# A change to a kernel

A Trainium2 kernel in raw Bass. Each change is traced through the code before it is run; then its result is given, and at the end why.

## The inputs

From the reference program:

~~~python
kernel_name = 'mk_adj_preln_d1_adj_1024_ce7db2'
_drawn_inputs = setup_inputs
def setup_inputs(seed: int = 0):
    np.random.seed(seed)
    _w = jnp.asarray
    def _rec_inputs():
        import jax
        import jax.numpy as jnp
        _gk = jax.random.key(seed)
        x = -0.0003929 + 0.9999 * jax.random.normal(jax.random.fold_in(_gk, 1), (32, 512, 1024), jnp.float32)
        _w = (1.0 + jnp.arange(512, dtype=jnp.float32)) ** -0.5
        _w = _w / _w.mean()
        _pij = jnp.clip(0.0078125 * _w[:, None] * _w[None, :], 0.0, 1.0)
        _a = jax.random.uniform(jax.random.fold_in(_gk, 2), (512, 512)) < _pij
        _a = jnp.logical_or(_a, jnp.swapaxes(_a, -1, -2))
        _a = jnp.logical_or(_a, jnp.eye(512, dtype=bool))
        _af = _a.astype(jnp.float32)
        _af = _af * jax.random.uniform(jax.random.fold_in(_gk, 3), (512, 512), jnp.float32, 0.05, 0.198159)
        adj = _af
        return x, adj
    x, adj = _rec_inputs()
    def _L0_gnn_setup():
        import jax, jax.numpy as jnp
        import numpy as np
        NEG_SLOPE = 0.01
        key = jax.random.key(seed)
        k1, k2, k3, k4, k5 = jax.random.split(key, 5)
        B, C, N, O = (32, 512, 1024, 512)
        x = jax.random.normal(k1, (B, C, N), dtype=jnp.float32)
        wq = jax.random.normal(k2, (C,), dtype=jnp.float32) * (1.0 / np.sqrt(C))
        wk = jax.random.normal(k3, (C,), dtype=jnp.float32) * (1.0 / np.sqrt(C))
        wm = jax.random.normal(k4, (O, C), dtype=jnp.float32) * (1.0 / np.sqrt(C))
        bm = jax.random.normal(k5, (O,), dtype=jnp.float32) * 0.01
        return {'x': x, 'wq': wq, 'wk': wk, 'wm': wm, 'bm': bm}
    _L0_gnn_all = _L0_gnn_setup()
    _L0_gnn_in = {k: v for k, v in _L0_gnn_all.items() if k in ('wq', 'wk', 'bm', )}
    del _L0_gnn_all
    return {
        "x": x,
        "adj": adj,
        "L0_gnn_wq": _L0_gnn_in["wq"],
        "L0_gnn_wk": _L0_gnn_in["wk"],
        "L0_gnn_bm": _L0_gnn_in["bm"],
    }
def setup_inputs(seed=0):
    import zlib
    import numpy as np
    out = dict(_drawn_inputs(seed))
    spreads = {}
    factors = {'L0_gnn_wq': 8.0, 'L0_gnn_wk': 8.0, 'L0_gnn_bm': 6.631}
    for name, (base, spread) in spreads.items():
        noise = np.random.default_rng([zlib.crc32(name.encode()), seed]).standard_normal(out[name].shape)
        drawn = base * np.exp(spread * noise) if base else spread * noise
        out[name] = jnp.asarray(drawn.astype(out[name].dtype))
    for name, factor in factors.items():
        out[name] = (out[name] * factor).astype(out[name].dtype)
    return out
~~~

## The kernel

This version passes the check below. Parts that the changes do not touch are left out, as marked.

~~~python
from contextlib import ExitStack
import concourse.bass as bass
from concourse import mybir
F32 = mybir.dt.float32
F16 = mybir.dt.float16
I32 = mybir.dt.int32
ALU = mybir.AluOpType
ACT = mybir.ActivationFunctionType
AX = mybir.AxisListType
P = 128
H_SCALE = 2.0 ** 10
P_SCALE = 2.0 ** 15
# ... lines 13 to 18 left out
def gnn_layer(nc, x, adj, wq, wk, bm, out):
    B, C, N = x.shape
    O = adj.shape[0]
    CT, NT, OT = C // P, N // P, O // P
    HALF = N // 2
# ... lines 24 to 29 stand in the diff
    with ExitStack() as ctx:
        def sb(name, shape, dt=F32):
            return ctx.enter_context(nc.sbuf_tensor(name, shape, dt))
        def bank(name):
            return ctx.enter_context(nc.psum_tensor(name, [P, 512], F32))
        def sem(name):
            return ctx.enter_context(nc.semaphore(name))
        xs = sb("xs", [P, CT, N])
        h_hi = sb("h_hi", [P, 2, CT, N], F16)
        h_lo = sb("h_lo", [P, 2, CT, N], F16)
        h32 = sb("h32", [P, 2, N])
        v_hi = sb("v_hi", [P, 2, NT, O], F16)
        v_lo = sb("v_lo", [P, 2, NT, O], F16)
        p_hi = sb("p_hi", [P, 2, NT, HALF], F16)
        p_lo = sb("p_lo", [P, 2, NT, HALF], F16)
        ab_row = sb("ab_row", [P, 2, N])
        den_row = sb("den_row", [P, 2, N])
        den_out = sb("den_out", [P, N])
        y = sb("y", [P, 2, HALF])
        res = sb("res", [P, U, HALF])
# ... lines 50 to 56 stand in the diff
        unscale_q = sb("unscale_q", [P, 2])
        wqk_row = den_out[:, :].rearrange("p (i c) -> p i c", i=2)
        x_second = res[:, :, :].rearrange("p (c h) n -> p c (h n)", h=2)
# ... lines 60 to 67 left out
        var_eps = sb("var_eps", [P, CT])
        rstd = sb("rstd", [P, CT])
        half_y2 = sb("half_y2", [P, CT])
# ... lines 71 to 96 stand in the diff
        s_x = [sem(f"x_loaded_{c}") for c in range(CT)]
        s_x1 = [sem(f"x1_loaded_{c}") for c in range(CT)]
        s_xr = [sem(f"x_residual_loaded_{k}") for k in range(U)]
        s_id = sem("identity_ready")
        s_abs = sem("abs_sums")
        s_su = sem("scaling_chain")
        s_wqk = sem("wqk_ready")
        s_wm = sem("wm_scaled")
        s_wt = sem("wmT_transposed")
        s_wh = sem("wmT_hi_ready")
        s_wl = sem("wmT_lo_ready")
        s_ln = sem("ln_chain")
        s_hhi = sem("h_hi_ready")
        s_h32 = sem("h32_ready")
        s_hlo = sem("h_split")
        s_qk = sem("qk_done")
        s_qc = sem("q_chain")
        s_qmT = sem("qmax_spread")
        s_exp = sem("exponentials")
        s_dw = sem("den_rows_written")
        s_dr = sem("den_rows_loaded")
# ... lines 118 to 124 stand in the diff
        s_plo = sem("p_lo_ready")
        s_v = sem("v_psum_done")
        s_vhi = sem("v_hi_ready")
        s_vlo = [sem(f"v_split_{i}") for i in range(2)]
        s_acc = sem("unit_accumulated")
        s_y = [sem(f"relu_done_{i}") for i in range(2)]
        s_add = sem("unit_finished")
        s_st = [sem(f"stored_{k}") for k in range(U)]
        def nxt(b, by=1):
            j = b[1] + by
            return (b[0] + j // 2, j % 2)
        def at(b, batch):
            return isinstance(b[0], int) and b == batch
        def cnt(b, per, n):
            return b[0] * (2 * per) + (b[1] * per + n)
        def wait(eng, semaphore, value):
            if not (isinstance(value, int) and value <= 0):
# ... lines 142 to 148 stand in the diff
        block = ctx.enter_context(nc.Block())
        @block.sync
        def _(sp):
            def channels(b, c):
                return x[b[0] * 2 + b[1], c * P:(c + 1) * P, :]
            def load_x(b, c):
                wait(sp, s_h32, cnt(b, CT, c + 1 - CT))
                sp.dma_start(xs[:, c, :], channels(b, c)).then_inc(s_x[c], 16)
            def tile_of(tensor, b, k):
                hf, ot = divmod(k, OT)
                return tensor[b[0] * 2 + b[1], ot * P:(ot + 1) * P, hf * HALF:(hf + 1) * HALF]
            def load_residual(b, k):
                wait(sp, s_st[k], cnt(b, 16, 0))
                sp.dma_start(res[:, k, :], tile_of(x, b, k)).then_inc(s_xr[k], 16)
            def store(b, k):
                sp.wait_ge(s_add, cnt(b, U, k + 1))
                sp.dma_start(tile_of(out, b, k), res[:, k, :]).then_inc(s_st[k], 16)
            def write_den_rows(b):
                sp.wait_ge(s_exp, cnt(b, 2, 1))
                with nc.allow_non_contiguous_dma(reason="8 floats per partition and row"):
                    sp.dma_start(den_dram.rearrange("r p t -> p r t"), cols[:, b[1], 0:2, :]).then_inc(s_dw, 16)
            def load_den_rows(b):
                sp.wait_ge(s_dw, cnt(b, 16, 16))
# ... lines 172 to 184 stand in the diff
            for c in range(CT):
                sp.dma_start(x_second[:, c, :], channels(second, c)).then_inc(s_x1[c], 16)
            write_den_rows(first)
            load_den_rows(first)
            for c in range(CT):
                sp.dma_start(xs[:, c, :], channels((1, 0), c)).then_inc(s_x[c], 16)
# ... lines 191 to 209 stand in the diff
                    load_residual(nxt(b), U - 1)
                if two:
                    write_den_rows(nxt(b, 2))
                    load_den_rows(nxt(b, 2))
            period((0, 0), True, True, True)
            period((0, 1), True, True, True)
            with sp.Fori(1, PAIRS - 1) as i:
# ... lines 217 to 222 left out
            for k in range(U):
                sp.wait_ge(s_st[k], 16 * B)
        @block.tensor
        def _(pe):
            def transposed_weights():
                pe.wait_ge(s_id, 2)
                for ot in range(OT):
                    pe.wait_ge(s_wm, ot + 1)
                    for ct in range(CT):
                        mm = pe.transpose(wmT_ps[ct][:, ot * P:(ot + 1) * P],
                                          wm_nat[:, ot, ct * P:(ct + 1) * P], ident[:, :])
                        if ot == OT - 1:
# ... lines 235 to 252 stand in the diff
                    wait(pe, s_y[nt % 2], cnt(b, U // 2, (nt + MIX) // 2 + 1 - U))
                else:
                    pe.wait_ge(s_vlo[nt % 2], cnt(b, NT // 2, (nt - MIX) // 2 + 1))
                ps, nodes = mix[nt % MIX], slice(nt * P, (nt + 1) * P)
                for ct in range(CT):
                    hi, lo = h_hi[:, b[1], ct, nodes], h_lo[:, b[1], ct, nodes]
                    pe.matmul(ps[:, :], hi, wmT_hi[:, ct, :], start=(ct == 0), stop=False)
                    pe.matmul(ps[:, :], hi, wmT_lo[:, ct, :], start=False, stop=False)
                    mm = pe.matmul(ps[:, :], lo, wmT_hi[:, ct, :], start=False, stop=(ct == CT - 1))
                mm.then_inc(s_v, 1)
            def unit(b, k, one):
                hf, ot = divmod(k, OT)
                if k >= MIX:
                    pe.wait_ge(s_y[k % 2], cnt(b, U // 2, (k - MIX) // 2 + 1))
                elif one:
                    pe.wait_ge(s_vlo[k % 2], cnt(nxt(b), NT // 2, (k + MIX) // 2 + 1))
                else:
# ... lines 270 to 275 stand in the diff
                        pe.wait_ge(s_plo, cnt(b, G, NT * hf + nt + 1))
                    pe.matmul(ps[:, :], v_hi[:, b[1], nt, chans], p_hi[:, hf, nt, :], start=(nt == 0), stop=False)
                    pe.matmul(ps[:, :], v_hi[:, b[1], nt, chans], p_lo[:, hf, nt, :], start=False, stop=False)
# ... lines 279 to 295 stand in the diff
            def period(b, one, two):
                for k in range(U):
                    unit(b, k, one)
# ... lines 299 to 306 stand in the diff
                v_tile(first, nt)
# ... lines 308 to 316 stand in the diff
            with pe.Fori(1, PAIRS) as i:
                period((i, 0), True, True)
                period((i, 1), True, True)
# ... lines 320 to 322 left out
        def _(act):
            def load_weights():
                for i, w in enumerate((wq, wk)):
                    act.dma_start(wqk_row[:, i, :], w.partition_broadcast(P)).then_inc(s_wr, 16)
                act.dma_start(wm_nat[:, :, :], adj.rearrange("(t p) c -> p t c", p=P)).then_inc(s_w, 16)
                with nc.allow_non_contiguous_dma(reason="512 weights and biases, once"):
# ... lines 329 to 340 left out
            def weights_upper():
                for ct in range(CT):
                    act.wait_ge(s_wt, ct + 1)
                    act.activation(wmT_hi[:, ct, :], wmT_ps[ct][:, :], ACT.Copy).then_inc(s_wh, 1)
            def h_upper(b, ct):
                if ct == 0:
                    act.wait_ge(s_ln, cnt(b, LN_OPS, LN_OPS))
                    wait(act, s_v, cnt(b, NT, -NT))
# ... lines 349 to 372 stand in the diff
                               scale=cols[:, b[1], 1, nt:nt + 1]).then_inc(s_lk, 1)
            def p_upper(b, t):
                hf, nt = divmod(t, NT)
                act.wait_ge(s_p, cnt(b, G, t + 1))
                if nt == 0:
                    wait(act, s_acc, cnt(b, U, OT * (hf + 1) - U))
                act.activation(p_hi[:, hf, nt, :], ring[t % RING][:, :], ACT.Copy, scale=P_SCALE).then_inc(s_phi, 1)
            def v_upper(b, nt):
                act.wait_ge(s_v, cnt(b, NT, nt + 1))
                act.activation(v_hi[:, b[1], nt, :], mix[nt % MIX][:, :], ACT.Copy,
                               scale=1.0 / H_SCALE).then_inc(s_vhi, 1)
            def relu(b, k):
                hf, ot = divmod(k, OT)
                act.wait_ge(s_acc, cnt(b, U, k + 1))
# ... lines 387 to 448 stand in the diff
                period((i, 0), True, True)
                period((i, 1), True, True)
            period((PAIRS, 0), True, False)
            period((PAIRS, 1), False, False)
        @block.vector
        def _(dve):
            def scaled_weights():
                n = [0]
                def link(ins):
                    n[0] += 1
                    ins.then_inc(s_su, 1)
                    dve.wait_ge(s_su, n[0])
                dve.wait_ge(s_abs, OT + 2)
                dve.wait_ge(s_wv, 16 * 3)
                link(dve.tensor_scalar(rows[:, :], rows[:, :], 1e-25, 1e30, ALU.max, ALU.min))
                link(dve.tensor_scalar(pow2[:, :].bitcast(I32), rows[:, :].bitcast(I32), 0x7F800000, None,
                                       ALU.bitwise_and))
                link(dve.reciprocal(inv2[:, :], pow2[:, :]))
                for i in range(2):
                    dve.tensor_scalar(wqk_col[:, i, :], wqk_col[:, i, :], inv2[:, OT + i:OT + i + 1], Q_BITS,
                                      ALU.mult, ALU.mult).then_inc(s_su, 1)
                dve.tensor_scalar(unscale_o[:, :], pow2[:, 0:OT], 1.0 / (V_BITS * P_SCALE), None,
                                  ALU.mult).then_inc(s_su, 1)
                dve.tensor_scalar(unscale_q[:, :], pow2[:, OT:OT + 2], 1.0 / (Q_BITS * H_SCALE), None,
# ... lines 473 to 481 stand in the diff
                    dve.tensor_tensor(wmT_lo[:, ct, :], wmT_ps[ct][:, :], wmT_hi[:, ct, :],
                                      ALU.subtract).then_inc(s_wl, 1)
            def statistics(b, ct):
                if at(b, second):
                    src = x_second
                    dve.wait_ge(s_x1[ct], 16)
                else:
                    src = xs
                    dve.wait_ge(s_x[ct], 16 if at(b, first) else cnt(b, 16, 0))
                for s in range(2):
                    ins = dve.bn_stats(stats[:, ct, s, :], src[:, ct, s * HALF:(s + 1) * HALF])
                if ct == CT - 1:
                    ins.then_inc(s_ln, 1)
            def normaliser(b):
                n = [1]
                def link(ins):
                    ins.then_inc(s_ln, 1)
                    n[0] += 1
                    dve.wait_ge(s_ln, cnt(b, LN_OPS, n[0]))
                dve.wait_ge(s_ln, cnt(b, LN_OPS, 1))
                dve.memset(half_y2[:, :], 0.0)
                for ct in range(CT):
                    ins = dve.bn_aggr(moments[:, ct, :], stats[:, ct, :, :].rearrange("p s j -> p (s j)"))
                link(ins)
                link(dve.tensor_scalar(var_eps[:, :], moments[:, :, 1], EPS, None, ALU.add))
                link(dve.tensor_scalar(rstd[:, :].bitcast(I32), var_eps[:, :].bitcast(I32), -0.5, float(0x5F3759DF),
                                       ALU.mult, ALU.add))
                for _ in range(NEWTON):
                    link(dve.scalar_tensor_tensor(out=half_y2[:, :], in0=rstd[:, :], scalar=-0.5, in1=rstd[:, :],
                                                  op0=ALU.mult, op1=ALU.mult))
                    link(dve.tensor_tensor(t_y[:, :], half_y2[:, :], var_eps[:, :], ALU.mult))
                    link(dve.scalar_tensor_tensor(out=rstd[:, :], in0=t_y[:, :], scalar=1.5, in1=rstd[:, :],
                                                  op0=ALU.add, op1=ALU.mult))
                link(dve.tensor_scalar(ln_scale[:, b[1], :], rstd[:, :], H_SCALE, None, ALU.mult))
                dve.scalar_tensor_tensor(out=ln_shift[:, b[1], :], in0=moments[:, :, 0], scalar=-H_SCALE,
                                         in1=rstd[:, :], op0=ALU.mult, op1=ALU.mult).then_inc(s_ln, 1)
                assert n[0] + 1 == LN_OPS
            def h_full_first(ct):
                dve.wait_ge(s_ln, LN_OPS)
                wait(dve, s_hlo, ct - 1)
                dve.tensor_scalar(h32[:, ct % 2, :], xs[:, ct, :], ln_scale[:, 0, ct:ct + 1],
                                  ln_shift[:, 0, ct:ct + 1], ALU.mult, ALU.add).then_inc(s_h32, 1)
            def h_lower_first(ct):
                dve.wait_ge(s_hhi, ct + 1)
# ... lines 526 to 534 stand in the diff
                dve.tensor_tensor(h_lo[:, b[1], ct, :], h32[:, ct % 2, :], h_hi[:, b[1], ct, :],
                                  ALU.subtract).then_inc(s_hlo, 1)
# ... lines 537 to 554 stand in the diff
                dve.tensor_scalar(logs[:, 2, :], qk[:, 1, :], qmax[:, 0:1], RATIO_CAP, ALU.add,
                                  ALU.min).then_inc(s_qc, 1)
            def denominator(b, nt):
                if nt == 0:
                    dve.wait_ge(s_exp, cnt(b, 2, 2))
                    dve.wait_ge(s_dr, cnt(b, 16, 16))
                for part in range(DEN_PARTS):
                    done = nt * DEN_PARTS + part
                    nodes = slice(part * DEN_LEN, (part + 1) * DEN_LEN)
                    if done >= DEN_PARTS:
                        dve.wait_ge(s_dn, cnt(b, D_OPS, done + 1 - DEN_PARTS))
                    dve.scalar_tensor_tensor(out=den_out[:, nodes], in0=den_row[:, 0, nodes],
                                             scalar=cols[:, b[1], 2, nt:nt + 1], in1=den_row[:, 1, nodes],
                                             op0=ALU.mult, op1=ALU.max,
                                             accum_out=den_part[:, part, nt:nt + 1]).then_inc(s_dn, 1)
            def row_scales(b):
                dve.wait_ge(s_dn, cnt(b, D_OPS, NT * DEN_PARTS))
                dve.tensor_tensor(den[:, :], den_part[:, 0, :], den_part[:, 1, :], ALU.add).then_inc(s_dn, 1)
                dve.wait_ge(s_dn, cnt(b, D_OPS, D_OPS - 2))
                dve.reciprocal(ab_col[:, 1, :], den[:, :]).then_inc(s_dn, 1)
                dve.wait_ge(s_dn, cnt(b, D_OPS, D_OPS - 1))
# ... lines 576 to 583 stand in the diff
                                         scalar=cols[:, b[1], 0, nt:nt + 1], in1=ring[t % RING][:, :],
                                         op0=ALU.mult, op1=ALU.max).then_inc(s_p, 1)
            def p_lower(b, t):
                hf, nt = divmod(t, NT)
                dve.wait_ge(s_phi, cnt(b, G, t + 1))
                dve.scalar_tensor_tensor(out=p_lo[:, hf, nt, :], in0=ring[t % RING][:, :], scalar=P_SCALE,
                                         in1=p_hi[:, hf, nt, :], op0=ALU.mult, op1=ALU.subtract).then_inc(s_plo, 1)
            def v_lower(b, nt):
                dve.wait_ge(s_vhi, cnt(b, NT, nt + 1))
# ... lines 593 to 654 stand in the diff
            v_lower(first, 2)
            denominator(first, 1)
            for ct in range(CT):
                h_lower(second, ct)
# ... lines 659 to 674 stand in the diff
                period((i, 0), True, True, True)
                period((i, 1), True, True, True)
            period((PAIRS - 1, 0), True, True, True)
# ... lines 678 to 680 left out
        @block.gpsimd
        def _(pool):
            pool.memset(ident[:, :], 1.0).then_inc(s_id, 1)
# ... lines 684 to 689 stand in the diff
                                   ALU.mult, ALU.mult).then_inc(s_wm, 1)
            def finish(b, k):
                pool.wait_ge(s_xr[k], cnt(b, 16, 16))
                pool.wait_ge(s_y[k % 2], cnt(b, U // 2, k // 2 + 1))
                pool.tensor_tensor(res[:, k, :], res[:, k, :], y[:, k % 2, :], ALU.add).then_inc(s_add, 1)
# ... lines 695 to 721 left out
~~~

## The check

Each version is built for the chip and then run in the instruction-level simulator with its race detector on. The run must end, and the outputs must be finite and agree with the reference within bounds. A version can fail by a data race, a semaphore race, a deadlock, NaN or inf, wrong values, a read of memory that it has not written, or a refusal by the build. The simulator fills memory that was never written with NaN and refuses most reads of bytes that still belong to an earlier tile. The race detector takes semaphore waits and drains, with what follows from them, as order. Queue order serves between TensorE's matmuls and transposes, except in the row-tile case below; on another engine it does not order a compute instruction's write after an earlier compute instruction's read, whatever the distance. It also counts as data races, when nothing orders them, two engines on one PSUM bank and 32-partition quadrant, reads included; two matmuls from different row tiles of one tiling mode into one bank and quadrant; and two Pool instructions in which different Q7 cores both read or both write the same 16 partitions, the cores being counted from each operand's start partition. A wait on an engine's compute instruction covers its earlier compute instructions. Most reads of SBUF or PSUM bytes last written under another tensor's name are refused, padding included.

## Change 1, to the kernel above

~~~diff
--- before.py
+++ after.py
@@ -24,6 +24,9 @@
     U = 2 * OT
     G = 2 * NT
     RING = 3
+    QG = 32
+    NQ = P // QG
+    QN = N // NQ
     MIX = 4
     assert C == O == 512 and HALF == 512 and B % 2 == 0 and B >= 8
     PAIRS = B // 2 - 1
@@ -50,7 +53,9 @@
         wmT_hi = sb("wmT_hi", [P, CT, O], F16)
         wmT_lo = sb("wmT_lo", [P, CT, O], F16)
         wm_nat = sb("wm_nat", [P, OT, C])
-        wqk = sb("wqk", [P, CT, 4], F16)
+        wqk = sb("wqk", [P, CT, QG], F16)
+        select = sb("select", [P, NQ, 2])
+        qk_rows = sb("qk_rows", [P, QN])
         ident = sb("ident", [P, P])
         bias_o = sb("bias_o", [P, OT])
         unscale_o = sb("unscale_o", [P, OT])
@@ -71,26 +76,28 @@
         t_y = sb("t_y", [P, CT])
         ln_scale = sb("ln_scale", [P, 2, CT])
         ln_shift = sb("ln_shift", [P, 2, CT])
-        qk4 = sb("qk4", [P, NT, 4])
         qk = sb("qk", [P, 2, NT])
-        qs = sb("qs", [P, 2, NT])
         qmax_p = sb("qmax_p", [P, 1])
         qmax = sb("qmax", [P, 1])
         logs = sb("logs", [P, 3, NT])
         cols = sb("cols", [P, 2, 3, NT])
         den_part = sb("den_part", [P, 2, NT])
         den = sb("den", [P, NT])
-        ab_col = sb("ab_col", [P, 2, NT])
+        ab_pad = sb("ab_pad", [P, P])
+        ab_col = ab_pad[:, 0:2 * NT].rearrange("p (r t) -> p r t", r=2)
+        ab_t = sb("ab_t", [2 * NT, P])
         den_dram = nc.dram_tensor("den_rows", (2, P, NT), F32, kind="Internal").ap()
         ab_dram = nc.dram_tensor("ab_rows", (2, NT, P), F32, kind="Internal").ap()
         mix = [bank(f"mix{i}") for i in range(MIX)]
         ring = [bank(f"p_ring{i}") for i in range(RING)]
         small = bank("small")
         wmT_ps = mix
-        first_rows = ring + [small]
         assert CT == 4 and NT == 8
-        qk_ps = small[:, 0:4 * NT].rearrange("p (t j) -> p t j", j=4)
-        qmax_ps = small[:, 128:256]
+        assert QN == 2 * P and NT == 2 * NQ
+        rows_ps = small[:, 0:QN]
+        ab_ps = small[:, 0:P]
+        qk_ps = small[:, QN:QN + 2 * NT].rearrange("p (c g i) -> p c g i", c=2, i=2)
+        qmax_ps = small[:, 384:384 + P]
         s_wr = sem("wq_wk_rows_loaded")
         s_wv = sem("wq_wk_bm_columns_loaded")
         s_w = sem("wm_loaded")
@@ -118,7 +125,9 @@
         s_dn = sem("denominator_chain")
         s_aw = sem("ab_rows_written")
         s_ar = sem("ab_rows_loaded")
-        s_a1 = sem("first_ab_rows_spread")
+        s_az = sem("ab_pad_zeroed")
+        s_aT = sem("ab_transposed")
+        s_at = sem("ab_rows_copied")
         s_lk = sem("leak_ready")
         s_p = sem("weight_ready")
         s_phi = sem("p_hi_ready")
@@ -142,7 +151,7 @@
                 eng.wait_ge(semaphore, value)
         first, second = (0, 0), (0, 1)
         LN_OPS = 3 + 3 * NEWTON + 2 + 1
-        Q_OPS = 9
+        Q_OPS = 7
         DEN_PARTS = 2
         DEN_LEN = N // DEN_PARTS
         D_OPS = NT * DEN_PARTS + 3
@@ -172,13 +181,14 @@
                 sp.dma_start(den_row[:, :, :].rearrange("p r n -> p (r n)"),
                              den_dram.rearrange("r p t -> (r p t)").partition_broadcast(P)).then_inc(s_dr, 16)
             def write_ab_rows(b):
-                sp.wait_ge(s_dn, cnt(b, D_OPS, D_OPS))
-                with nc.allow_non_contiguous_dma(reason="2048 floats into node order"):
-                    sp.dma_start(ab_dram.rearrange("r t p -> p r t"), ab_col[:, :, :]).then_inc(s_aw, 16)
+                sp.wait_ge(s_at, cnt(b, 1, 1))
+                sp.dma_start(ab_dram.rearrange("r t p -> (r t) p"), ab_t[:, :]).then_inc(s_aw, 16)
             def load_ab_rows(b):
-                sp.wait_ge(s_aw, cnt(b, 16, 0))
-                sp.dma_start(ab_row[:, :, :].rearrange("p r n -> p (r n)"),
-                             ab_dram.rearrange("r t p -> (r t p)").partition_broadcast(P)).then_inc(s_ar, 16)
+                sp.wait_ge(s_aw, cnt(b, 16, 16))
+                for hf in range(2):
+                    nodes = slice(hf * HALF, (hf + 1) * HALF)
+                    sp.dma_start(ab_row[:, :, nodes],
+                                 ab_dram.rearrange("r t p -> r (t p)")[:, nodes].partition_broadcast(P)).then_inc(s_ar, 16)
             for c in range(CT):
                 sp.dma_start(xs[:, c, :], channels(first, c)).then_inc(s_x[c], 16)
             sp.wait_ge(s_w, 16)
@@ -191,19 +201,20 @@
             for k in range(U):
                 sp.wait_ge(s_h32, CT + k // 2 + 1)
                 load_residual(first, k)
+            write_ab_rows(first)
+            load_ab_rows(first)
             write_den_rows(second)
             load_den_rows(second)
             def period(b, one, two, three):
                 store(b, 0)
                 for k in range(1, U):
+                    if one and k == 4:
+                        write_ab_rows(nxt(b))
+                        load_ab_rows(nxt(b))
                     store(b, k)
                     if one:
                         load_residual(nxt(b), k - 1)
-                        if k == 3:
-                            write_ab_rows(nxt(b))
-                        if k == 4:
-                            load_ab_rows(nxt(b))
-                    if three and k == 6:
+                    if three and k == 4:
                         for c in range(CT):
                             load_x(nxt(b, 3), c)
                 if one:
@@ -235,18 +246,31 @@
                             mm.then_inc(s_wt, 1)
             def project_qk(b):
                 pe.wait_ge(s_hlo, cnt(b, CT, CT))
-                for nt in range(NT):
-                    for ct in range(CT):
-                        for part, hp in enumerate((h_hi, h_lo)):
-                            mm = pe.matmul(qk_ps[:, nt, :], hp[:, b[1], ct, nt * P:(nt + 1) * P], wqk[:, ct, :],
-                                           start=(ct == 0 and part == 0), stop=(ct == CT - 1 and part == 1))
+                if not at(b, second):
+                    wait(pe, s_at, cnt(b, 1, 0))
+                for ct in range(CT):
+                    for part, hp in enumerate((h_hi, h_lo)):
+                        for g in range(NQ):
+                            mm = pe.matmul(rows_ps[g * QG:(g + 1) * QG, :], wqk[:, ct, :],
+                                           hp[:, b[1], ct, g * QN:(g + 1) * QN],
+                                           start=(ct == 0 and part == 0), stop=(ct == CT - 1 and part == 1),
+                                           tile_position=(0, g * QG))
+                mm.then_inc(s_qk, 1)
+            def select_qk(b):
+                pe.wait_ge(s_qc, cnt(b, Q_OPS, 1))
+                for c in range(2):
+                    mm = pe.matmul(qk_ps[:, c, :, :], qk_rows[:, c * P:(c + 1) * P], select[:, :, :],
+                                   start=True, stop=True)
                 mm.then_inc(s_qk, 1)
             def spread_qmax(b):
-                pe.wait_ge(s_qc, cnt(b, Q_OPS, 5))
+                pe.wait_ge(s_qc, cnt(b, Q_OPS, 3))
                 pe.transpose(qmax_ps, qmax_p[:, 0:1].to_broadcast([P, P]), ident[:, :]).then_inc(s_qmT, 1)
+            def transpose_ab(b):
+                if at(b, first):
+                    pe.wait_ge(s_az, 1)
+                pe.wait_ge(s_dn, cnt(b, D_OPS, D_OPS))
+                pe.transpose(ab_ps, ab_pad[:, :], ident[:, :]).then_inc(s_aT, 1)
             def v_tile(b, nt):
-                if nt == 0:
-                    pe.wait_ge(s_hlo, cnt(b, CT, CT))
                 if nt < MIX and at(b, second):
                     pe.wait_ge(s_vlo[nt % 2], (nt + MIX) // 2 + 1)
                 elif nt < MIX:
@@ -270,6 +294,8 @@
                     pe.wait_ge(s_y[k % 2], cnt(b, U // 2, (k + MIX) // 2 + 1 - U // 2))
                 ps, chans = mix[k % MIX], slice(ot * P, (ot + 1) * P)
                 for nt in range(NT):
+                    if one and k == MIX and nt == 4:
+                        transpose_ab(nxt(b))
                     if k == 0 and nt < 2:
                         pe.wait_ge(s_vlo[nt], cnt(b, NT // 2, NT // 2))
                     if ot == 0:
@@ -279,17 +305,11 @@
                     mm = pe.matmul(ps[:, :], v_lo[:, b[1], nt, chans], p_hi[:, hf, nt, :],
                                    start=False, stop=(nt == NT - 1))
                 mm.then_inc(s_acc, 1)
-            def spread_first_ab():
-                pe.wait_ge(s_dn, D_OPS)
-                for r in range(2):
-                    for t in range(NT):
-                        mm = pe.transpose(first_rows[2 * r + t // 4][:, (t % 4) * P:(t % 4 + 1) * P],
-                                          ab_col[:, r, t:t + 1].to_broadcast([P, P]), ident[:, :])
-                mm.then_inc(s_a1, 1)
             def v_phase(b):
+                project_qk(b)
                 for nt in range(NT):
-                    if nt == 1:
-                        project_qk(b)
+                    if nt == 2:
+                        select_qk(b)
                     if nt == 4:
                         spread_qmax(b)
                     v_tile(b, nt)
@@ -299,8 +319,9 @@
                 if two:
                     v_phase(nxt(b, 2))
             transposed_weights()
-            pe.wait_ge(s_wqk, 1)
+            pe.wait_ge(s_wqk, 3)
             project_qk(first)
+            select_qk(first)
             spread_qmax(first)
             pe.wait_ge(s_wl, CT)
             for nt in range(NT):
@@ -308,9 +329,11 @@
             project_qk(second)
             for nt in range(NT):
                 if nt == 1:
+                    select_qk(second)
+                if nt == 2:
                     spread_qmax(second)
-                if nt == 5:
-                    spread_first_ab()
+                if nt == 4:
+                    transpose_ab(first)
                 v_tile(second, nt)
             period((0, 0), True, True)
             period((0, 1), True, True)
@@ -349,24 +372,20 @@
                 src = x_second if at(b, second) else xs
                 act.activation(h_hi[:, b[1], ct, :], src[:, ct, :], ACT.Relu, bias=ln_shift[:, b[1], ct:ct + 1],
                                scale=ln_scale[:, b[1], ct:ct + 1]).then_inc(s_hhi, 1)
-            def normalise(b, ct):
-                h_upper(b, ct)
+            def h_full(b, ct):
                 wait(act, s_hlo, cnt(b, CT, ct - 1))
                 src = x_second if at(b, second) else xs
                 act.activation(h32[:, ct % 2, :], src[:, ct, :], ACT.Relu, bias=ln_shift[:, b[1], ct:ct + 1],
                                scale=ln_scale[:, b[1], ct:ct + 1]).then_inc(s_h32, 1)
-            def copy_first_a(hf):
-                act.wait_ge(s_a1, 1)
-                act.activation(ab_row[:, 0, hf * HALF:(hf + 1) * HALF], first_rows[hf][:, :],
-                               ACT.Copy).then_inc(s_ar, 4)
             def exponentials(b):
                 act.wait_ge(s_qc, cnt(b, Q_OPS, Q_OPS))
                 act.activation(cols[:, b[1], 0:2, :], logs[:, 0:2, :], ACT.Exp).then_inc(s_exp, 1)
                 act.activation(cols[:, b[1], 2, :], logs[:, 2, :], ACT.Exp, scale=1.0 - LEAK).then_inc(s_exp, 1)
             def leak(b, t):
                 hf, nt = divmod(t, NT)
+                if nt == 0:
+                    act.wait_ge(s_ar, cnt(b, 32, 16 * (hf + 1)))
                 if t == 0:
-                    act.wait_ge(s_ar, cnt(b, 16, 16))
                     act.wait_ge(s_exp, cnt(b, 2, 1))
                 wait(act, s_plo, cnt(b, G, t - RING + 1 if t >= RING else 0))
                 act.activation(ring[t % RING][:, :], ab_row[:, 1, hf * HALF:(hf + 1) * HALF], ACT.Copy,
@@ -387,62 +406,76 @@
                 wait(act, s_add, cnt(b, U, k - 1))
                 act.activation(y[:, k % 2, :], mix[k % MIX][:, :], ACT.Relu, bias=bias_o[:, ot:ot + 1],
                                scale=unscale_o[:, ot:ot + 1]).then_inc(s_y[k % 2], 1)
-            def half_0(b, v, first_tile=0):
-                leak(b, 0)
-                leak(b, 1)
-                for nt in range(NT):
-                    if v and nt + first_tile < NT:
-                        v_upper(v, nt + first_tile)
-                    p_upper(b, nt)
-                    if nt < NT - 2:
-                        leak(b, nt + 2)
-                    if v and not first_tile and nt == 5:
-                        exponentials(v)
             def period(b, one, two):
+                h = nxt(b, 2)
                 leak(b, NT)
                 leak(b, NT + 1)
                 for nt in range(NT):
                     p_upper(b, NT + nt)
                     if nt < NT - 2:
                         leak(b, NT + nt + 2)
-                    if nt == 2:
-                        relu(b, 0)
-                    if nt == 4:
-                        relu(b, 1)
-                    if nt == 6:
-                        relu(b, 2)
+                    if two and nt in (0, 3, 7):
+                        h_upper(h, (0, 3, 7).index(nt))
+                    if two and nt in (1, 5):
+                        h_full(h, nt // 4)
+                    if nt in (2, 4, 6):
+                        relu(b, nt // 2 - 1)
+                if two:
+                    h_upper(h, 3)
                 relu(b, 3)
+                if two:
+                    h_full(h, 2)
+                    h_full(h, 3)
                 relu(b, 4)
-                if two:
-                    normalise(nxt(b, 2), 0)
-                    normalise(nxt(b, 2), 1)
-                relu(b, 5)
-                if two:
-                    normalise(nxt(b, 2), 2)
-                    normalise(nxt(b, 2), 3)
-                relu(b, 6)
-                if one and not two:
-                    half_0(nxt(b), None)
+                if one:
+                    n = nxt(b)
+                    leak(n, 0)
+                    leak(n, 1)
+                    for nt in range(NT):
+                        p_upper(n, nt)
+                        if nt < NT - 2:
+                            leak(n, nt + 2)
+                        if nt == 0:
+                            relu(b, 5)
+                        if nt == 4:
+                            relu(b, 6)
+                else:
+                    relu(b, 5)
+                    relu(b, 6)
                 relu(b, 7)
                 if two:
-                    half_0(nxt(b), nxt(b, 2))
+                    for nt in range(NT):
+                        v_upper(h, nt)
+                        if nt == 4:
+                            exponentials(h)
             load_weights()
             absolute_sums()
             for ct in range(CT):
                 h_upper(first, ct)
+            h_full(first, 2)
             weights_upper()
+            h_full(first, 3)
             exponentials(first)
-            for nt in range(CT):
+            for nt in range(3):
                 v_upper(first, nt)
             for ct in range(CT):
-                normalise(second, ct)
-                v_upper(first, CT + ct)
+                h_upper(second, ct)
+                h_full(second, ct)
+                v_upper(first, 3 + ct)
+            v_upper(first, 7)
+            v_upper(second, 0)
+            v_upper(second, 1)
+            v_upper(second, 2)
             exponentials(second)
-            for nt in range(5):
-                v_upper(second, nt)
-            copy_first_a(0)
-            copy_first_a(1)
-            half_0(first, second, 5)
+            v_upper(second, 3)
+            leak(first, 0)
+            leak(first, 1)
+            for nt in range(NT):
+                p_upper(first, nt)
+                if nt < NT - 2:
+                    leak(first, nt + 2)
+                if nt % 2 == 0:
+                    v_upper(second, 4 + nt // 2)
             period((0, 0), True, True)
             period((0, 1), True, True)
             with act.Fori(1, PAIRS) as i:
@@ -473,9 +506,16 @@
                                   ALU.mult).then_inc(s_su, 1)
                 n[0] += 4
                 dve.wait_ge(s_su, n[0])
-                hi = wqk[:, :, :].rearrange("p t (i s) -> p s i t", s=2)
+                link(dve.memset(wqk[:, :, :], 0.0))
+                hi = wqk[:, :, 0:4].rearrange("p t (i s) -> p s i t", s=2)
                 link(dve.tensor_copy(hi[:, 0], wqk_col[:, :, :]))
                 dve.tensor_tensor(hi[:, 1], wqk_col[:, :, :], hi[:, 0], ALU.subtract).then_inc(s_wqk, 1)
+                dve.wait_ge(s_id, 2)
+                pairs = ident[:, :].rearrange("p (g j) -> p g j", g=NQ)[:, :, 0:4].rearrange("p g (i s) -> p s g i", s=2)
+                link(dve.tensor_tensor(select[:, :, :], pairs[:, 0], pairs[:, 1], ALU.add))
+                for i in range(2):
+                    dve.tensor_scalar(select[:, :, i], select[:, :, i], unscale_q[:, i:i + 1], None,
+                                      ALU.mult).then_inc(s_wqk, 1)
             def weights_lower():
                 for ct in range(CT):
                     dve.wait_ge(s_wh, ct + 1)
@@ -526,9 +566,9 @@
                 dve.wait_ge(s_h32, ct + 1)
                 dve.scalar_tensor_tensor(out=h_lo[:, 0, ct, :], in0=h32[:, ct % 2, :], scalar=0.0,
                                          in1=h_hi[:, 0, ct, :], op0=ALU.max, op1=ALU.subtract).then_inc(s_hlo, 1)
-            def copy_first_b(hf):
-                dve.wait_ge(s_a1, 1)
-                dve.tensor_copy(ab_row[:, 1, hf * HALF:(hf + 1) * HALF], first_rows[2 + hf][:, :]).then_inc(s_ar, 4)
+            def copy_ab(b):
+                dve.wait_ge(s_aT, cnt(b, 1, 1))
+                dve.tensor_copy(ab_t[:, :], ab_ps[0:2 * NT, :]).then_inc(s_at, 1)
             def h_lower(b, ct):
                 dve.wait_ge(s_hhi, cnt(b, CT, ct + 1))
                 dve.wait_ge(s_h32, cnt(b, CT, ct + 1))
@@ -537,18 +577,19 @@
             def q_link(b, n, ins):
                 ins.then_inc(s_qc, 1)
                 dve.wait_ge(s_qc, cnt(b, Q_OPS, n))
+            def q_rows(b):
+                dve.wait_ge(s_qk, cnt(b, 2, 1))
+                dve.tensor_copy(qk_rows[:, :], rows_ps).then_inc(s_qc, 1)
             def q_head(b):
-                dve.wait_ge(s_qk, cnt(b, 1, 1))
-                q_link(b, 1, dve.tensor_copy(qk4[:, :, :], qk_ps))
-                parts = qk4[:, :, :].rearrange("p t (i s) -> p s i t", s=2)
-                q_link(b, 2, dve.tensor_tensor(qs[:, :, :], parts[:, 0], parts[:, 1], ALU.add))
+                dve.wait_ge(s_qk, cnt(b, 2, 2))
                 for i in range(2):
-                    q_link(b, 3 + i, dve.tensor_scalar(qk[:, i, :], qs[:, i, :], unscale_q[:, i:i + 1], None,
-                                                       ALU.mult))
+                    ins = dve.tensor_copy(qk[:, i, :].rearrange("p (g c) -> p c g", c=2), qk_ps[:, :, :, i])
+                    if i == 0:
+                        q_link(b, 2, ins)
                 dve.tensor_reduce(qmax_p[:, :], qk[:, 0, :], AX.X, ALU.max).then_inc(s_qc, 1)
             def q_tail(b):
                 dve.wait_ge(s_qmT, cnt(b, 1, 1))
-                q_link(b, 6, dve.tensor_reduce(qmax[:, :], qmax_ps, AX.X, ALU.max))
+                q_link(b, 4, dve.tensor_reduce(qmax[:, :], qmax_ps, AX.X, ALU.max))
                 dve.tensor_scalar(logs[:, 0, :], qk[:, 0, :], qmax[:, 0:1], None, ALU.subtract).then_inc(s_qc, 1)
                 dve.tensor_scalar(logs[:, 1, :], qk[:, 0, :], qmax[:, 0:1], LEAK, ALU.subtract,
                                   ALU.mult).then_inc(s_qc, 1)
@@ -576,8 +617,9 @@
                 dve.tensor_tensor(ab_col[:, 0, :], cols[:, b[1], 2, :], ab_col[:, 1, :], ALU.mult).then_inc(s_dn, 1)
             def weight(b, t):
                 hf, nt = divmod(t, NT)
+                if nt == 0:
+                    dve.wait_ge(s_ar, cnt(b, 32, 16 * (hf + 1)))
                 if t == 0:
-                    dve.wait_ge(s_ar, cnt(b, 16, 16))
                     dve.wait_ge(s_exp, cnt(b, 2, 1))
                 dve.wait_ge(s_lk, cnt(b, G, t + 1))
                 dve.scalar_tensor_tensor(out=ring[t % RING][:, :], in0=ab_row[:, 0, hf * HALF:(hf + 1) * HALF],
@@ -593,62 +635,60 @@
                 dve.scalar_tensor_tensor(out=v_lo[:, b[1], nt, :], in0=mix[nt % MIX][:, :], scalar=1.0 / H_SCALE,
                                          in1=v_hi[:, b[1], nt, :], op0=ALU.mult,
                                          op1=ALU.subtract).then_inc(s_vlo[nt % 2], 1)
-            def half_0(b, v, stats_of, first_tile=0):
+            def half_0(b):
                 weight(b, 0)
                 for nt in range(NT):
                     if nt < NT - 1:
                         weight(b, nt + 1)
-                    if v and nt + first_tile < NT:
-                        v_lower(v, nt + first_tile)
                     p_lower(b, nt)
-                    if v and not first_tile and nt == 1:
-                        q_head(v)
-                    if v and not first_tile and nt == 3:
-                        q_tail(v)
-                    if stats_of and nt >= NT - CT:
-                        statistics(stats_of, nt - NT + CT)
             def period(b, one, two, three):
-                if one and not two:
-                    for nt in range(NT):
-                        denominator(nxt(b), nt)
-                    row_scales(nxt(b))
+                h = nxt(b, 2)
                 weight(b, NT)
                 for nt in range(NT):
                     if nt < NT - 1:
                         weight(b, NT + nt + 1)
-                    if two:
+                    if one:
                         denominator(nxt(b), nt)
                     p_lower(b, NT + nt)
+                if one:
+                    row_scales(nxt(b))
                 if two:
-                    row_scales(nxt(b))
-                    if at(b, first):
-                        for ct in range(CT):
-                            statistics(nxt(b, 2), ct)
-                    normaliser(nxt(b, 2))
-                    for ct in range(CT):
-                        h_lower(nxt(b, 2), ct)
+                    h_lower(h, 0)
+                    h_lower(h, 1)
                 if one:
-                    half_0(nxt(b), nxt(b, 2) if two else None, nxt(b, 3) if three else None)
+                    copy_ab(nxt(b))
+                if two:
+                    h_lower(h, 2)
+                    h_lower(h, 3)
+                if one:
+                    half_0(nxt(b))
+                if two:
+                    q_rows(h)
+                    for nt in range(NT):
+                        v_lower(h, nt)
+                        if nt == 1:
+                            q_head(h)
+                        if nt == 3:
+                            q_tail(h)
+                        if three and 2 <= nt < 2 + CT:
+                            statistics(nxt(b, 3), nt - 2)
+                        if three and nt == 6:
+                            normaliser(nxt(b, 3))
             for ct in range(CT):
                 statistics(first, ct)
             normaliser(first)
             h_full_first(0)
             h_full_first(1)
             scaled_weights()
-            h_lower_first(0)
-            h_lower_first(1)
-            h_full_first(2)
-            h_full_first(3)
-            h_lower_first(2)
-            h_lower_first(3)
+            for ct in range(CT):
+                h_lower_first(ct)
+            q_rows(first)
             weights_lower()
             q_head(first)
             q_tail(first)
-            statistics(second, 0)
-            statistics(second, 1)
+            for ct in range(CT):
+                statistics(second, ct)
             v_lower(first, 0)
-            statistics(second, 2)
-            statistics(second, 3)
             normaliser(second)
             v_lower(first, 1)
             denominator(first, 0)
@@ -659,16 +699,29 @@
                 v_lower(first, 3 + ct)
                 denominator(first, 2 + ct)
             v_lower(first, 7)
+            q_rows(second)
             denominator(first, 6)
             q_head(second)
             denominator(first, 7)
             row_scales(first)
+            v_lower(second, 0)
             q_tail(second)
-            for nt in range(5):
-                v_lower(second, nt)
-            copy_first_b(0)
-            copy_first_b(1)
-            half_0(first, second, None, 5)
+            v_lower(second, 1)
+            statistics((1, 0), 0)
+            v_lower(second, 2)
+            statistics((1, 0), 1)
+            copy_ab(first)
+            v_lower(second, 3)
+            statistics((1, 0), 2)
+            statistics((1, 0), 3)
+            normaliser((1, 0))
+            weight(first, 0)
+            for nt in range(NT):
+                if nt < NT - 1:
+                    weight(first, nt + 1)
+                p_lower(first, nt)
+                if nt % 2 == 0:
+                    v_lower(second, 4 + nt // 2)
             period((0, 0), True, True, True)
             period((0, 1), True, True, True)
             with dve.Fori(1, PAIRS - 1) as i:
@@ -684,6 +737,7 @@
             pool.wait_ge(s_id, 1)
             pool.affine_select(out=ident[:, :], in_=ident[:, :], compare_op=ALU.is_equal, fill=0.0, base=0,
                                pattern=[[-1, P]], channel_multiplier=1).then_inc(s_id, 1)
+            pool.memset(ab_pad[:, :], 0.0).then_inc(s_az, 1)
             pool.wait_ge(s_su, 3)
             for ot in range(OT):
                 pool.tensor_scalar(wm_nat[:, ot, :], wm_nat[:, ot, :], inv2[:, ot:ot + 1], V_BITS,
~~~

### Trace

1. Hunks in order.
   - Constants: QG=32, NQ=4, QN=256.
   - SBUF: `wqk` widens to [P,CT,32]; `select`, `qk_rows`, `ab_pad`, `ab_t` are new; `qk4`, `qs` go; `ab_col` becomes a view of `ab_pad`.
   - PSUM bank `small`: `rows_ps` columns 0..255, `ab_ps` 0..127, `qk_ps` 256..271, `qmax_ps` 384..511.
   - Semaphores: `s_a1` goes; `s_az`, `s_aT`, `s_at` come. `Q_OPS` 9 to 7.
   - SP: ab rows leave from `ab_t`, and the load is two DMAs on `s_ar`.
   - PE: column-tiled `project_qk`, new `select_qk`, `transpose_ab`.
   - ACT: `h_full`, reordered periods. DVE: new `q_rows`, `copy_ab`, reordered periods. Pool: `ab_pad` memset.

2. Space. `wqk` grows 32 to 256 B; `select` 32, `qk_rows` 1024, `ab_pad` 512 in place of 64, `ab_t` 512 are added; `qk4` and `qs` return 192. Growth is about 2.2 KiB. The printed large tensors are: xs 16384, h_hi and h_lo 16384 each, h32 8192, v_hi and v_lo 16384 each, p_hi and p_lo 16384 each, ab_row 8192, den_row 8192, den_out 4096, y 4096, res 16384, wmT pair 8192, wm_nat 8192. The sum is 180224 B, well under about 208 KiB. Room remains.

3. Operand legality of `project_qk`. Stationary `wqk[:, ct, :]` is [128,32] fp16, moving is [128,256] fp16, and the output is 32 partitions from 0/32/64/96 with 256 fp32 columns. `tile_position=(0, g*QG)` agrees with the output start. These are column tiles in one bank but different quadrants, all in row position 0. The PSUM page keeps `first_mm` to the written quadrant, so four interleaved groups do not clear one another. Each group is ct=0..3 by two parts with one start. Columns 4..31 of `wqk` are zero from the new memset, so all 128 output partitions are written.

4. `wqk` writes. `link(memset)` waits, `link(tensor_copy(hi[:,0]))` waits, then the subtract increments `s_wqk`. The rearrange `p t (i s) -> p s i t` gives [P,2,2,CT], with `hi[:, 0]` matching `wqk_col[:, :, :]` of [P,2,CT]. With n=2+..., `n[0] += 4` covers four unlinked increments, and later links continue at +1 each. Does another reader of `s_su` count on the total? Pool waits for 3, still the first three. Lines 473 to 481 are in the diff. Fine.

5. `select`. `pairs` takes `ident` as g blocks of 32, columns 0..3, split (i s): `pairs[:,0]` is [P,4,2]. Row 32g+2i+s has a 1 in column (g,i). After link, two scalings by `unscale_q` write disjoint strides, each incrementing `s_wqk`. PE waits for 3. `unscale_q` was awaited in the four. `ident` is complete at `s_id` 2. The two scalings are in place per instruction, reading what the linked add wrote. Closed.

6. Does `select_qk` compute q and k? `qk_rows[:, c*P:(c+1)*P]` as stationary fp32 [128,128], moving `select` [128,4,2] fp32. out[m,(g,i)] = sum over rows of group g, which is the node g*256+c*128+m. Node tile t = 2g+c. `q_head` copies `qk_ps[:, :, :, i]` ([P,c,g]) into `qk[:, i].rearrange("(g c) -> c g")`: t=2g+c. The layout agrees. Each start clears the bits of the whole bank on all quadrants, but c=0's group is one matmul and its data stay. Finished `rows_ps` data stay too.

7. `small` bank collisions and reuse. Sequence: project (PE, `s_qk` 1), q_rows (DVE waits 1, `s_qc` 1), select (PE waits `s_qc` 1, `s_qk` 2), q_head (DVE waits 2; `s_qc` 2 and 3), spread (PE waits 3), q_tail (waits `s_qmT`, `s_qc` 4). transpose_ab: waits `s_dn` full; then copy_ab reads.
   Is q_tail's `qmax_ps` read (count 4) before `transpose_ab` ordered for that batch? For first: transpose_ab(first) is after spread(second) at nt==4, before `v_tile(second,4)`. What orders q_tail(second)'s DVE read of `qmax_ps` against PE `transpose_ab(first)` writing the same bank? transpose_ab(first) waits `s_dn` D_OPS, met by row_scales(first), which the DVE code places before `v_lower(second,0)` and `q_tail(second)`. So that wait does not cover q_tail(second). PE spread_qmax(second) at nt=2, then v_tile(second,2), v_tile(second,3), then transpose_ab at nt=4. v_tile(second,nt<4) waits `s_vlo[nt%2] >= (nt+4)//2+1`: nt=3 gives `s_vlo[1]>=4`, that is v_lower(first,7), also before q_tail. A bank collision between `qmax_ps` read and `ab_ps` write is therefore open so far.

8. Follow the order on both queues. DVE: ..., v_lower(first,7), q_rows(second), denominator(first,6), q_head(second), denominator(first,7), row_scales(first), v_lower(second,0), q_tail(second). PE: project(second), v0, select, v1, spread, v2, v3, transpose_ab(first). Once `s_dn` reaches D_OPS, DVE still has `v_lower(second, 0)` and then the `tensor_reduce(qmax[:, :], qmax_ps, ...)` to do. PE's only gates on the transpose are `s_az` and `s_dn`. Neither is incremented after q_tail(second), and no wait made by v2 or v3 looks past v_lower(first,7). In the other direction, q_tail waits on `s_qmT`, which the earlier spread raised; it says nothing of the later transpose. ACT's `exponentials(second)` does wait on `Q_OPS`, but PE takes nothing from ACT between spread and the transpose. The pair is unordered both ways.

9. Do they share a bank and quadrants? `ab_ps = small[:, 0:P]` and `qmax_ps = small[:, 384:384 + P]`, 128 partitions each. The columns are disjoint, so no value is overwritten; but the bank and all four quadrants are the same. The Trainium skill's PSUM page says a TensorE write and a VectorE read on one bank and quadrant collide even at disjoint columns, so the guard must be by bank. Before the change the first spread into `small` stood at nt == 5, after v_tile(second,4), whose `s_vlo[0]` wait asks for v_lower(second,0); that stood after q_tail(second). The new order puts v_lower(second,0) before q_tail and moves the transpose to nt == 4, so this chain is lost.

10. Does the steady state share it? transpose_ab(nxt(b)) waits row_scales(nxt(b)), which DVE issues a period after q_tail(nxt(b)). project_qk(h) waits `s_at` at cnt(h,1,0): for (1,0) that is 2 copies, both after earlier q_tails. Only the first transpose is exposed.

11. `ab_pad`: does the Pool memset race row_scales' write of `ab_col`? DVE has no direct wait on `s_az`. The memset precedes Pool's `s_wm` scalings; PE waits `s_wm`, raises `s_wt`, ACT waits it and raises `s_wh`, and weights_lower waits `s_wh` before row_scales(first). That chain orders it. Columns 16..127 stay zero, so the transpose reads only written bytes.

12. `s_ar`: `load_ab_rows` issues two DMAs back to back, both `.then_inc(s_ar, 16)`, and readers wait `cnt(b, 32, 16 * (hf + 1))`. For first, hf=0 asks for 16 of a possible 32. The DMA page says two DMAs in flight on one semaphore can fill the count with a mix, even from one queue, so 16 does not prove that half 0 landed. This is a second suspicion, of the semaphore kind. It is met later: these DMAs wait `s_at`, which copy_ab(first) raises, and copy_ab stands after q_tail(second) on DVE.

13. Remaining reuse. `ab_t` is rewritten by copy_ab(nxt) after `weight(b, NT)` waited for all of `s_ar` for b, which followed `s_aw`; the earlier store from `ab_t` is done. `ab_row` is reloaded after `s_at` of nxt, behind every weight of b, each of which waited for its leak. Both are ordered.

14. Deadlock in the prologue: PE's project_qk(first) needs h_lower_first(3), which needs ACT h_full(first,3) after weights_upper; this needs `s_wt`, which PE issues in transposed_weights first. `h_full_first` supplies h32 0 and 1, ACT 2 and 3; `h_full(first,2)` waits `s_hlo` 1, and h_lower_first(0) itself waits only for `s_hhi` and `s_h32` 1. No cycle there. In a period, SP's write_ab_rows at k=4 waits copy_ab, which PE reaches in unit 4, gated by relu(b,0). It drains.

15. Weighing. The earliest fault is PE's `transpose_ab(first)` writing bank `small` with nothing ordering it against DVE's q_tail(second) read of `qmax_ps` in the same bank and quadrants. It holds on every schedule as an unordered pair. The two-DMA count on `s_ar` comes behind it. The forecast is a data race, of the PSUM bank kind, in the prologue.

Verdict before the run: it fails with a data race (chance of passing: 8 in 100).

### Result

The version failed with a data race.

~~~text
PsumBankConflict: PSUM bank conflict (core 0): PE WRITE(small) and the earlier DVE READ(small) both use PSUM bank 7, partitions 0-31, and nothing orders them: the earlier instruction is DVE instruction #120 and engine PE is only synchronized with DVE instructions through #118.
Prior Instruction I-4193 : DVE TensorReduce wait:S[qmax_spread]>=2 out=[dt.float32@qmax_set:[[1, 128], [1, 1]]] in=[dt.float32@small_set+384:[[512, 128], [1, 128]]] op=AluOpType.max axis=AxisListType.X  update:S[q_chain]++1
Current Instruction I-917 :  PE Matmult wait:S[denominator_chain]>=19 out=[dt.float32@small_set:[[512, 128], [1, 128]]] in=[dt.float32@ident_set:[[128, 128], [1, 128]], dt.float32@ab_pad_set:[[128, 128], [1, 128]]] start_tensor_calc=True stop_tensor_calc=True is_transpose=True tile_size=(128, 128) tile_position=(0, 0)  update:S[ab_transposed]++1
~~~

## Trying a fix

Steps 7 to 9 found this: DVE #120 is `q_tail(second)`'s TensorReduce of `qmax_ps`, while `denominator_chain` >= 19 covers only #118, `row_scales(first)`. `transpose_ab(first)` must also wait for `s_qc` 7+4=11. Step 12's shared `s_ar` needs one semaphore per half.

~~~diff
--- before.py
+++ after.py
@@ -125,5 +125,5 @@
         s_dn = sem("denominator_chain")
         s_aw = sem("ab_rows_written")
-        s_ar = sem("ab_rows_loaded")
+        s_ar = [sem(f"ab_rows_loaded_{i}") for i in range(2)]
         s_az = sem("ab_pad_zeroed")
         s_aT = sem("ab_transposed")
@@ -189,5 +189,5 @@
                     nodes = slice(hf * HALF, (hf + 1) * HALF)
                     sp.dma_start(ab_row[:, :, nodes],
-                                 ab_dram.rearrange("r t p -> r (t p)")[:, nodes].partition_broadcast(P)).then_inc(s_ar, 16)
+                                 ab_dram.rearrange("r t p -> r (t p)")[:, nodes].partition_broadcast(P)).then_inc(s_ar[hf], 16)
             for c in range(CT):
                 sp.dma_start(xs[:, c, :], channels(first, c)).then_inc(s_x[c], 16)
@@ -269,4 +269,5 @@
                 if at(b, first):
                     pe.wait_ge(s_az, 1)
+                    pe.wait_ge(s_qc, cnt(second, Q_OPS, 4))
                 pe.wait_ge(s_dn, cnt(b, D_OPS, D_OPS))
                 pe.transpose(ab_ps, ab_pad[:, :], ident[:, :]).then_inc(s_aT, 1)
@@ -385,5 +386,5 @@
                 hf, nt = divmod(t, NT)
                 if nt == 0:
-                    act.wait_ge(s_ar, cnt(b, 32, 16 * (hf + 1)))
+                    act.wait_ge(s_ar[hf], cnt(b, 16, 16))
                 if t == 0:
                     act.wait_ge(s_exp, cnt(b, 2, 1))
@@ -619,5 +620,5 @@
                 hf, nt = divmod(t, NT)
                 if nt == 0:
-                    dve.wait_ge(s_ar, cnt(b, 32, 16 * (hf + 1)))
+                    dve.wait_ge(s_ar[hf], cnt(b, 16, 16))
                 if t == 0:
                     dve.wait_ge(s_exp, cnt(b, 2, 1))
~~~

The new wait orders the first transpose after the `qmax_ps` read. It cannot close a cycle: `q_tail(second)` needs only `spread_qmax(second)` and `v_tile(second, 0)`, both earlier on PE. Each half of `ab_row` now has its own count of 16 per batch, and the next load follows `copy_ab`, behind both waits. One semaphore is added. A hidden fault in the reordered periods remains the main risk, but a pass is likelier. Chance of passing: 82 in 100.

The patched version passed the check.

The run confirms that the added `s_qc` wait cures the race; the patched version was not run on a chip. It holds the first transpose, and `v_tile(second, 4)` behind it on PE, until the `qmax_ps` read ends; no later transpose takes this wait. The `s_ar` split keeps the two-part load, but no run tested it alone. The forecast's "needs only" is too narrow: `q_tail(second)` also needs `select_qk(second)` and ACT's `v_upper(second, 0)`. Neither waits for the transpose, so there is still no cycle.

## Why change 1 failed

The rule, from the run and from the Trainium skill's PSUM page, is that engines must be kept apart by bank and quadrant, even at disjoint columns. A chip whose two accesses overlap raises PSUM_COLLISION and can read wrong data, so the harm is real; this was not run there.

The trace in hindsight. The forecast was right, by the right cause; steps 7 to 9 decided it.

Two side figures are false. Step 2: "Growth is about 2.2 KiB"; the change adds 224+32+1024+448+512-192 = 2048 B, 2 KiB. Step 4: "With n=2+..."; three links come before `n[0] += 4`, so it goes from 3 to 7. Neither bears on the verdict.

Step 8's "Neither is incremented after q_tail(second)" is too broad: `denominator(second)` raises `s_dn` again in the first period, but the 19 that PE awaits is reached before `q_tail(second)`, so the conclusion stands. In step 14 what PE reaches in unit 4 is `transpose_ab`; `copy_ab` is DVE's.

Step 12's second fault, two DMAs sharing `s_ar`, is settled by neither run: the first stopped at the bank conflict, and the patched version had already split the semaphore. The Trainium skill's DMA page supports it, since completions of the second DMA can fill the count of 16 awaited for the first half.

To carry over. When PSUM scratch views are packed into one bank and any access to them, or a wait between them, moves either way, find for each access the waits that order it against every other engine's accesses to any view in that bank and quadrant, reads included.
